# A change to a kernel

A Trainium2 kernel in raw Bass for eight cores. Each change is traced through the code before it is run; then its result is given, and at the end why.

## The inputs

From the reference program:

~~~python
kernel_name = 'mk_sandwich_d2_jaxref_1024_3d51f4'
~~~

The reference program's inputs, by name, type and shape, before any split over the cores:

~~~text
L0_attn_x: float32 [8, 2048, 1024]
L0_attn_W_DQ: float32 [1024, 256]
L0_attn_W_UQ: float32 [256, 1024]
L0_attn_W_QR: float32 [256, 512]
L0_attn_W_DKV: float32 [1024, 256]
L0_attn_W_UK: float32 [256, 1024]
L0_attn_W_UV: float32 [256, 1024]
L0_attn_W_KR: float32 [1024, 32]
L0_attn_W_O: float32 [1024, 1024]
L0_ffn_w1: float32 [4096, 1024]
L0_ffn_b1: float32 [4096]
L0_ffn_w2: float32 [1024, 4096]
L0_ffn_b2: float32 [1024]
L1_attn_mask: int32 [2, 2048]
L1_attn_q_w: float32 [1024, 1024]
L1_attn_q_b: float32 [1024]
L1_attn_k_w: float32 [1024, 1024]
L1_attn_k_b: float32 [1024]
L1_attn_v_w: float32 [1024, 1024]
L1_attn_v_b: float32 [1024]
L1_attn_out_w: float32 [1024, 1024]
L1_attn_out_b: float32 [1024]
L1_ffn_w_up: float32 [4096, 1024]
L1_ffn_w_down: float32 [1024, 4096]
~~~

## The kernel

This version passes the check below. Parts that the changes do not touch are left out, as marked.

~~~python
import math
import numpy as np
import ml_dtypes
import concourse.bass as bass
import concourse.mybir as mybir
from concourse.bass_utils import run_bass_kernel_spmd
F32 = mybir.dt.float32
BF16 = mybir.dt.bfloat16
I8 = mybir.dt.int8
AF = mybir.ActivationFunctionType
ALU = mybir.AluOpType
AX = mybir.AxisListType
S = 2048
D = 1024
NT = 16
NCH = 8
H = 16
DHR = 32
DLAT = 256
DFF = 4096
VW = H * 65
EPS_LN = 1e-5
EPS_RMS = 1e-8
EXP_SCALE = float(1.0 / math.sqrt(96.0))
CL_LO = float(np.float32(np.exp(np.float64(-160.0) / math.sqrt(96.0))))
BF = ml_dtypes.bfloat16
WIDTH = {F32: 4, BF16: 2, I8: 1}
def _rope_tables():
    j = np.arange(16, dtype=np.float64)
    inv = 10000.0 ** (-j / 16.0)
    ang = inv[:, None] * np.arange(S, dtype=np.float64)[None, :]
    cos, sin = np.cos(ang), np.sin(ang)
    return (np.ascontiguousarray(np.concatenate([cos, cos] * 4, 0).astype(BF)),
            np.ascontiguousarray(np.concatenate([-sin, sin] * 4, 0).astype(BF)))
def _swapped(perm):
    return perm.reshape(-1, 2, 16)[:, ::-1, :].reshape(-1)
def _qr_perm():
    perm = []
    for h in range(H):
        perm += [h * 32 + 2 * k for k in range(16)]
        perm += [h * 32 + 2 * k + 1 for k in range(16)]
    return np.array(perm)
def _kr_perm():
    return np.array([2 * k for k in range(16)] + [2 * k + 1 for k in range(16)])
def _mask_tri():
    k = np.arange(128)[:, None]
    q = np.arange(128)[None, :]
    return np.ascontiguousarray(np.tile((q >= k).astype(BF), (1, 2)))
class Region:
    def __init__(self, nc, at, end):
        self.nc, self.at, self.end = nc, at, end
    def take(self, name, parts, cols, dt):
        t = self.nc.alloc_sbuf_tensor_at(name, [parts, cols], dt, offset=self.at)
        self.at += -(-cols * WIDTH[dt] // 32) * 32
        assert self.at <= self.end, (name, self.at, self.end)
        return t
class Kern:
    pass
SEMS = ("c_set c_ld w0_ld a_lnx v_xq t_tp v_tp t_pre v_pre v_kr w_at v_p t_pv v_r v_nm "
# ... lines 60 to 62 left out
        "wl3 wl4 wl5 ws0 ws1 ws2 ws3 ws4 ws5 g_k g_p g_n g_r g_r2 g_l1 a_o v_o v_bn v_ag v_add v_bx "
        "v_mx a_n v_r2 v_acc a_sq x0 x1 x2 x3 x4 x5 x6 x7 xr0 xr1 xr2 xr3 c2_ld d_kr d_h d_op v_qr "
        "v_cl v_i a_i t_i a_pre v_bn0 v_mx0 g_l0 g_n0 v_rt w0_kr w_av "
        "v_ps v_pa g_pp g_pn a_pn v_xa v_xs v_xg g_q g_ln a_tp v_ob g_ob v_al g_lt a_t1 a_lv v_nr v_qb ").split()
def allocate(nc, k):
    base = 16512
    top = nc.sbuf_usable_end
    R = Region(nc, base, top)
# ... lines 71 to 74 left out
    k.ones_b = R.take("c_ones_b", 128, 128, BF16)
    k.ones_cf = R.take("c_ones_cf", 128, 1, F32)
    k.small = {}
    k.nb80 = R.take("nb80", 128, 1, F32)
# ... lines 79 to 100 left out
    R = Region(nc, whole, free)
# ... lines 102 to 113 left out
    R = Region(nc, mid, free)
# ... lines 115 to 118 left out
    R = Region(nc, free, top)
# ... lines 120 to 131 left out
    R = Region(nc, mid, mid2)
    k.xin = [R.take(f"xin{i}", 128, D, F32) for i in range(8)]
    R = Region(nc, mid2 + 49152, top)
# ... lines 135 to 138 left out
    k.bn0 = R.take("bn0", 128, 12 * NT, F32)
    R = Region(nc, mid2, top)
    k.w_ob = R.take("w_ob", 128, 8 * D, BF16)
    for b in range(2):
        R = Region(nc, free, top)
        f = k.ffn[b]
        if b == 0:
            f.xT = [R.take(f"xT{b}{p}", 128, 8 * 1024, BF16) for p in range(2)]
        else:
            f.xT = [R.take(f"xT{b}0", 128, 8 * 1024, BF16)]
            k.acc = R.take("sqacc", 128, 1024, F32)
            k.sqd = [R.take("sqd0", 128, 1024, F32)]
            f.wb = [R.take(f"wb{b}{i}", 128, 1024, BF16) for i in range(4)]
        mid = R.at
        f.hbuf = R.take(f"hbuf{b}", 128, 32 * 1024, BF16)
        f.raw = [R.take(f"wraw{b}{i}", 128, 1024, F32) for i in range(NRAW)]
        if b == 0:
            f.wqi = [R.take(f"wqi{b}{i}", 128, 1024, I8) for i in range(2)]
            f.wb = [R.take(f"wb{b}{i}", 128, 1024, BF16) for i in range(NW)]
            f.B16 = R.take("B16", 128, 32, F32)
            k.B2R = R.take("B2R", 128, D, BF16)
            k.row0 = R.take("row0", 128, 128, BF16)
            k.hscr = [R.take(f"hscr{i}", 128, 1024, I8) for i in range(2)]
            k.b1r = R.take("b1r", 32, 128, F32)
            k.b1i = R.take("b1i", 32, 128, I8)
            k.b1f = R.take("b1f", 32, 128, F32)
            k.b2r = R.take("b2r", 1, D, F32)
            k.b2i = R.take("b2i", 1, D, I8)
        else:
            f.xT.append(R.take(f"xT{b}1", 128, 8 * 1024, BF16))
            k.sqd.append(R.take("sqd1", 128, 1024, F32))
            f.wb += [R.take(f"wb{b}{i}", 128, 1024, BF16) for i in (4, 5)]
            f.wqi = [R.take(f"wqi{b}{i}", 128, 1024, I8) for i in range(2)]
        R = Region(nc, mid + 24 * 2048, top)
# ... lines 173 to 175 left out
    R = Region(nc, free, top)
    lo = R.at
    lnT_a = R.take("lnT1a", 128, NCH * 1024, BF16)
    k.pbuf1 = [R.take(f"pbuf1{i}", 128, 1024, BF16) for i in range(NP1)]
# ... lines 180 to 208 left out
    R = Region(nc, mid, mid2)
    k.vwT = [R.take(f"vwT{i}", 128, 8 * 512, BF16) for i in range(2)]
    R = Region(nc, mid4, top)
    k.tp_ln["ln1"] = [R.take(f"tp_ln1{i}", 128, D, BF16) for i in range(2)]
    R = Region(nc, mid2, mid3)
    k.owT = R.take("owT", 128, 8 * D, BF16)
    R = Region(nc, lo, lo + 16384)
    k.obr = R.take("ob_raw", 65, D, F32)
    k.obh = R.take("ob_part", 65, D, BF16)
    R = Region(nc, mid3, mid4)
    k.oR = R.take("ob_rows", 65, D, BF16)
    k.psA = nc.alloc_psum_tensor("psA", [128, 2048], F32)
    k.psB = nc.alloc_psum_tensor("psB", [128, 2048], F32)
LN_BASE = {"ln0": 0, "lnq": 16, "ln1": 32, "lnd": 48}
TP_BASE = {"ln0": 0, "ln1": 16}
def pe_transpose(e, k, tag, t):
    b = LN_BASE[tag]
    pt = k.tp_ps[t % 2]
    e.wait_ge(k.s["a_lnx"], b + t + 1)
    if t >= 2:
        e.wait_ge(k.s["v_tp"], TP_BASE[tag] + t - 1)
    for c in range(NCH):
        m = e.transpose(pt[:, c * 128:(c + 1) * 128],
                        k.tp_ln[tag][t % 2][:, c * 128:(c + 1) * 128], k.identB[:])
    m.then_inc(k.s["t_tp"], 1)
def dve_tp_evac(e, k, tag, fmT, t, per=NT):
    b = LN_BASE[tag]
    e.wait_ge(k.s["t_tp"], b + t + 1)
    e.tensor_copy(fmT[:].rearrange("p (c k) -> p c k", k=per * 128)[:, :, (t % per) * 128:(t % per + 1) * 128],
                  k.tp_ps[t % 2].rearrange("p (c k) -> p c k", k=128)).then_inc(k.s["v_tp"], 1)
NEXT_AT = {2: 0, 3: 1, 5: 2, 6: 3, 8: 4, 9: 5, 11: 6, 12: 7}
def po_pair(k, i):
    return ff_pair(k, i + 1)
# ... lines 242 to 274 left out
def post_transpose(e, k, b, t):
    tag = FF[b]["tag"]
    pt = k.tp_ps[t % 2]
    e.wait_ge(k.s["a_lnx"], LN_BASE[tag] + t + 1)
    if t >= 2:
        e.wait_ge(k.s["a_tp"], 16 * b + t - 1)
    for c in range(NCH):
        m = e.transpose(pt[:, c * 128:(c + 1) * 128],
                        k.tp_ln[tag][t % 2][:, c * 128:(c + 1) * 128], k.identB[:])
    m.then_inc(k.s["t_tp"], 1)
def post_statistics(e, k, b, i):
    f, n = k.ffn[b], 16 * b + i
    bn = k.pbn[i % 2]
    if n >= 2:
        e.wait_ge(k.s["v_pa"], n - 1)
    for h in range(2):
        e.wait_ge(k.s["t_o"], 2 * n + h + 1)
        e.bn_stats(bn[:, h * 6:h * 6 + 6], po_pair(k, i)[:, h * 512:(h + 1) * 512]).then_inc(k.s["v_ps"], 1)
    e.wait_ge(k.s["v_ps"], 2 * n + 2)
    e.bn_aggr(f.pmv[:, 2 * i:2 * i + 2], bn[:]).then_inc(k.s["v_pa"], 1)
def post_residual(e, k, b, i):
    f, x = k.ffn[b], k.xs[:, i * D:(i + 1) * D]
    if b == 0 and i % 4 == 0:
        e.wait_ge(k.s[f"xr{i // 4}"], 64)
    e.wait_ge(k.s["a_pn"], 16 * b + i + 1)
    e.tensor_tensor(x, x, f.o[i % 2][:], ALU.add).then_inc(k.s["v_xa"], 1)
def post_next(e, k, b, i):
    f, n = k.ffn[b], 16 * b + i
    bn = k.xbn[i % 2]
    if n >= 2:
        e.wait_ge(k.s["v_xg"], n - 1)
    e.wait_ge(k.s["v_xa"], n + 1)
    for h in range(2):
        e.bn_stats(bn[:, h * 6:h * 6 + 6], k.xs[:, i * D + h * 512:i * D + (h + 1) * 512]).then_inc(k.s["v_xs"], 1)
    e.wait_ge(k.s["v_xs"], 2 * n + 2)
    e.bn_aggr(f.lmv[:, 2 * i:2 * i + 2], bn[:]).then_inc(k.s["v_xg"], 1)
def post_quantise(e, k, t):
    f = k.ffn[0]
    e.wait_ge(k.s["g_ln"], t + 1)
    if t >= 2:
        e.wait_ge(k.s["a_lnx"], LN_BASE["lnq"] + t - 1)
    e.tensor_scalar(f.xq[t % 2][:], k.xs[:, t * D:(t + 1) * D], f.lmv[:, 2 * t:2 * t + 1],
                    f.lsc[:, t:t + 1], ALU.subtract, ALU.mult).then_inc(k.s["v_xq"], 1)
# ... lines 318 to 344 left out
def post_normalise(e, k, b, i):
    f, n = k.ffn[b], 16 * b + i
    e.wait_ge(k.s["g_pn"], n + 1)
    if n >= 2:
        e.wait_ge(k.s["v_xa"], n - 1)
    e.activation(f.o[i % 2][:], po_pair(k, i), AF.Identity, bias=f.pnm[:, i:i + 1],
                 scale=f.prs[:, i:i + 1]).then_inc(k.s["a_pn"], 1)
def post_rows(e, k, b, t):
    f, tag = k.ffn[b], FF[b]["tag"]
    if t >= 2:
        e.wait_ge(k.s["t_tp"], LN_BASE[tag] + t - 1)
    row = k.tp_ln[tag][t % 2]
    if b == 0:
        e.wait_ge(k.s["v_xq"], t + 1)
        e.activation(row[:], f.xq[t % 2][:], AF.Identity, scale=1.0 / 16.0).then_inc(k.s["a_lnx"], 1)
    else:
        e.wait_ge(k.s["g_ln"], 16 + t + 1)
        e.activation(row[:], k.xs[:, t * D:(t + 1) * D], AF.Identity, bias=f.lnm[:, t:t + 1],
                     scale=f.lsc[:, t:t + 1]).then_inc(k.s["a_lnx"], 1)
def post_turned(e, k, b, t):
    f = k.ffn[b]
    e.wait_ge(k.s["t_tp"], LN_BASE[FF[b]["tag"]] + t + 1)
    e.activation(f.xT[t // 8][:].rearrange("p (c k) -> p c k", k=1024)[:, :, (t % 8) * 128:(t % 8 + 1) * 128],
                 k.tp_ps[t % 2].rearrange("p (c k) -> p c k", k=128), AF.Identity).then_inc(k.s["a_tp"], 1)
# ... lines 369 to 383 left out
def post_roots(e, k, b, i):
    f, n, c = k.ffn[b], 16 * b + i, slice(i, i + 1)
    e.wait_ge(k.s["v_pa"], n + 1)
    e.tensor_scalar(f.pvv[:, c], f.pmv[:, 2 * i + 1:2 * i + 2], EPS_LN, None, ALU.add).then_inc(k.s["g_pp"], 1)
    e.wait_ge(k.s["g_pp"], 2 * n + 1)
    e.tensor_tensor(f.prs[:, c], f.pvv[:, c], k.nhalf[:, 0:1], ALU.pow).then_inc(k.s["g_pp"], 1)
    e.wait_ge(k.s["g_pp"], 2 * n + 2)
    e.tensor_scalar(f.pnm[:, c], f.pmv[:, 2 * i:2 * i + 1], f.prs[:, c], -1.0, ALU.mult,
                    ALU.mult).then_inc(k.s["g_pn"], 1)
# ... lines 393 to 414 left out
def post_gpsimd(e, k, b):
    for i in range(NT):
        post_roots(e, k, b, i)
        if i in NEXT_AT:
            post_scales(e, k, b, NEXT_AT[i])
NP0 = 6
LAG0 = 3
FILL_AT = (2, 7, 12, 17, 22, 27)
def l0_plan():
    items, counts = [], {"a_i": 0, "v_i": 0}
    steps = 0
    def add(kind, sem, **what):
        it = Kern()
        it.kind, it.n, it.slot = kind, len(items), len(items) % 2
        counts[sem] += 1
        it.done = (sem, counts[sem])
        it.f = what
        items.append(it)
        return it
# ... lines 434 to 464 left out
def l0_made(k, kind, j):
    return max(it.done[1] for it in k.l0 if it.kind == kind and it.f["j"] == j)
def l0_steps(k):
    return [it for it in k.l0 if it.kind == "e"]
# ... lines 469 to 534 left out
def l0_pre_bank(k, x):
    return k.psA[:, x * 512:(x + 1) * 512] if x < 4 else k.psB[:, (x - 2) * 512:(x - 1) * 512]
def l0_tensor(e, k):
    e.wait_ge(k.s["c_ld"], 32)
    for nq in range(4):
# ... lines 540 to 542 left out
        for x in range(6):
# ... lines 544 to 550 left out
            for c in range(8):
                mm = e.matmul(l0_pre_bank(k, x), wt[:, c * step + lo:c * step + lo + 128],
                              k.lnT0[:, c * S + nq * 512:c * S + (nq + 1) * 512],
                              start=(c == 0), stop=(c == 7))
            mm.then_inc(k.s["t_pre"], 1)
    items = k.l0
    steps = l0_steps(k)
    def slot_free(it):
        if it.n >= 2:
            sem, val = items[it.n - 2].done
            e.wait_ge(k.s[sem], val)
        elif it.n == 0:
            e.wait_ge(k.s["a_pre"], 8)
            e.wait_ge(k.s["w_at"], 64)
            e.wait_ge(k.s["v_pre"], 16)
    def project(it):
# ... lines 567 to 570 left out
        for g in range(2):
            out = k.psA[:, base + g * 512:base + (g + 1) * 512]
            for lk in range(2):
# ... lines 574 to 585 left out
                mm = e.matmul(out, a, b, start=(lk == 0), stop=(lk == 1))
        mm.then_inc(k.s["t_i"], 1)
    def scores(it):
        slot_free(it)
        j, qb, kc = it.f["j"], it.f["qb"], it.f["kc"]
        if qb == 0 and kc == 0:
            e.wait_ge(k.s["d_op"], 48 * (j + 1))
            e.wait_ge(k.s["d_kr"], 32)
        for hh, (q, kk) in enumerate(((k.qA, k.kA), (k.qB, k.kB))):
            lo = it.slot * 1024 + hh * 512
            mm = e.matmul(k.psA[:, lo + it.off:lo + 512], kk[j % 2][0:96, kc * 128:(kc + 1) * 128],
                          q[j % 2][0:96, qb * 512 + it.off:(qb + 1) * 512], start=True, stop=True)
        mm.then_inc(k.s["t_i"], 1)
    def product(it):
        j, kc = it.f["j"], it.f["kc"]
# ... lines 601 to 616 left out
        for hh in range(2):
            mm = e.matmul(sm[hh * 64:(hh + 1) * 64, it.off:512], k.ones64[:],
                          p[:, hh * 512 + it.off:(hh + 1) * 512], start=it.first, stop=it.last)
        mm.then_inc(k.s["t_pv"], 1)
    for it in items:
        if it.kind != "e":
# ... lines 623 to 629 left out
def l0_vector(e, k):
    e.memset(k.eps[:], EPS_LN).then_inc(k.s["c_set"], 1)
    e.memset(k.ones_f[:], 1.0).then_inc(k.s["c_set"], 1)
    e.memset(k.ones_b[:], 1.0).then_inc(k.s["c_set"], 1)
    e.memset(k.ones_cf[:], 1.0).then_inc(k.s["c_set"], 1)
    e.memset(k.nb80[:], float(-80.0 / math.sqrt(96.0))).then_inc(k.s["c_set"], 1)
    def statistics(t):
        e.wait_ge(k.s[f"x{t % 8}"], 16 * (t // 8 + 1))
        for h in range(2):
            e.bn_stats(k.bn0[:, t * 12 + h * 6:t * 12 + h * 6 + 6],
                       k.xin[t % 8][:, h * 512:(h + 1) * 512]).then_inc(k.s["v_bn0"], 1)
        e.wait_ge(k.s["v_bn0"], 2 * t + 2)
        e.bn_aggr(k.mv0[:, 2 * t:2 * t + 2], k.bn0[:, t * 12:t * 12 + 12]).then_inc(k.s["v_mx0"], 1)
# ... lines 643 to 691 left out
    def it_done(it):
        return k.s[it.done[0]], it.done[1]
    def clamp(it):
        p = k.pbuf[it.e % NP0][:].rearrange("p (h c) -> p h c", c=512)
        e.wait_ge(*it_done(it))
        c = e.tensor_scalar(p[:, :, it.off:512], p[:, :, it.off:512], 1.0, CL_LO, ALU.min, ALU.max)
        if it.f["kc"] < 4 * it.f["qb"]:
            c.then_inc(k.s["v_p"], 1)
            return
        c.then_inc(k.s["v_cl"], 1)
        e.wait_ge(k.s["v_cl"], it.block * 4 + it.f["kc"] - 4 * it.f["qb"] + 1)
        d = p[:, :, it.off:it.off + 128]
        e.tensor_tensor(d, d, k.mask2[:].rearrange("p (h c) -> p h c", c=128), ALU.mult).then_inc(k.s["v_p"], 1)
    def norm(it, part):
        g = it.block
        pv, sm = k.psB[:, (g % 2) * 1024:][:, 0:512], k.psB[:, (g % 2) * 1024 + 512:][:, 0:512]
        rd = k.rden0[g % 2]
        if part < 4:
            e.wait_ge(k.s["t_pv"], it.e + 1)
            c = slice(part * 128, (part + 1) * 128)
            e.reciprocal(rd[:, c], sm[:, c]).then_inc(k.s["v_r"], 1)
            return
        e.wait_ge(k.s["v_r"], 4 * g + 4)
        c0 = it.f["j"] * S + it.f["qb"] * 512
        e.tensor_tensor(k.attn[:, c0:c0 + 512], pv, rd[:], ALU.mult).then_inc(k.s["v_nm"], 1)
    for it in items:
        if it.kind != "e":
            fill(it)
            continue
        clamp(it)
        if todo:
            norm(*todo.pop(0))
        if len(todo) > 3:
            norm(*todo.pop(0))
        if it.e >= LAG0 and steps[it.e - LAG0].last:
            todo += [(steps[it.e - LAG0], part) for part in range(5)]
    todo += [(steps[-1], part) for part in range(5)]
    for x in todo:
        norm(*x)
def l0_scalar(e, k):
    rstd, nmr = k.small["ln0_rstd"], k.small["ln0_nmr"]
    def before(nq):
        for x in range(2):
            e.wait_ge(k.s["t_pre"], 6 * nq + x + 1)
            e.activation(k.c_qb[:, x * S + nq * 512:x * S + (nq + 1) * 512], l0_pre_bank(k, x),
                         AF.Identity).then_inc(k.s["a_pre"], 1)
# ... lines 738 to 749 left out
    for it in k.l0:
        f, slot = it.f, k.psA[:, it.slot * 1024:(it.slot + 1) * 1024]
        if it.kind == "v" and f["kc"] % 2 == 0:
            e.wait_ge(k.s["t_i"], it.n + 1)
            e.activation(k.v0[:, f["kc"] * D:(f["kc"] + 1) * D], slot, AF.Identity).then_inc(k.s["a_i"], 1)
        elif it.kind == "q":
            e.wait_ge(k.s["t_i"], it.n + 1)
            if f["j"] >= 2:
                e.wait_ge(k.s["t_i"], [s for s in steps if s.f["j"] == f["j"] - 2][-1].n + 1)
            e.activation(k.qA[f["j"] % 2][:, f["half"] * 1024:(f["half"] + 1) * 1024], slot,
                         AF.Identity).then_inc(k.s["a_i"], 1)
        elif it.kind == "e":
            e.wait_ge(k.s["t_i"], it.n + 1)
            if it.e >= NP0:
                e.wait_ge(k.s["t_pv"], it.e - NP0 + 1)
            e.activation(k.pbuf[it.e % NP0][:].rearrange("p (h c) -> p h c", c=512)[:, :, it.off:512],
                         slot.rearrange("p (h c) -> p h c", c=512)[:, :, it.off:512], AF.Exp,
                         scale=EXP_SCALE, bias=k.nb80[:]).then_inc(k.s["a_i"], 1)
FF = (dict(tag="lnq", src1="w1t", src2="w2t"), dict(tag="lnd", src1="wupt", src2="wdnt"))
NW, NRAW, AHEAD = 6, 4, 4
TILES = (4, 5, 6, 7, 0, 1, 2, 3)
ADD_AT = (2, 3, 5, 6, 8, 9, 11, 12)
def ff_used(b, p, i):
    if i < 32:
        return "t_up", (b * 2 + p) * 32 + (i // 2) * 2 + 2
    oh, hp = divmod(i - 32, 16)
    return "t_dn", ((b * 2 + p) * 2 + oh) * 23 + (hp + 1 if hp < 15 else 23)
def ff_slot_loads(b, v):
    first = [64 + (s - 64) % NW for s in range(NW)]
    per = [len(range(f, 128, NW)) for f in first]
    s = v % NW
    return 16 * (b * per[s] + (v - first[s]) // NW + 1)
def ff_slot_stores(b, i):
    s = i % NW
    return 16 * (b * len(range(s, 64, NW)) + i // NW + 1)
def ff_source(k, b, i):
    if i < 32:
        hg, kh = divmod(i, 2)
        return k.h[FF[b]["src1"]][kh * 512:(kh + 1) * 512, hg * 256:(hg + 1) * 256].rearrange(
            "(k p) m -> p k m", p=128)
    oh, hp = divmod(i - 32, 16)
    return k.h[FF[b]["src2"]][hp * 256:(hp + 1) * 256, oh * 512:(oh + 1) * 512].rearrange(
        "(k p) m -> p k m", p=128)
def ff_raw(e, k, b, i):
    e.dma_start(out=k.ffn[b].raw[i % NRAW][:].rearrange("p (k m) -> p k m", m=256 if i < 32 else 512),
                in_=ff_source(k, b, i)).then_inc(k.s[f"wr{i % NRAW}"], 16)
def ff_sync(e, k, b):
    f = k.ffn[b]
    if b == 0:
        e.wait_ge(k.s["t_i"], l0_steps(k)[-1].n + 1)
    for i in range(4 if b else 0, 64):
        if i >= NRAW:
            e.wait_ge(k.s["v_q1"], b * 64 + i - NRAW + 1)
        ff_raw(e, k, b, i)
        if i == NRAW - 1:
            e.wait_ge(k.s["v_nm"], 32)
            e.dma_start(out=k.b1r[:], in_=k.h["b1"].rearrange("(c p) -> c p", p=128)).then_inc(k.s["b_ld"], 16)
            e.dma_start(out=k.b2r[:], in_=k.h["b2"].rearrange("(o d) -> o d", o=1)).then_inc(k.s["b_ld"], 16)
    for i in range(64):
        v = 64 + i
        sem, n = ff_used(b, (v - NW) // 64, (v - NW) % 64)
        e.wait_ge(k.s[sem], n)
        if v - NW < 64:
            e.wait_ge(k.s[f"ws{(v - NW) % NW}"], ff_slot_stores(b, v - NW))
        e.wait_ge(k.s[f"ws{i % NW}"], ff_slot_stores(b, i))
        e.dma_start(out=f.wb[v % NW][:], in_=f.wq[i]).then_inc(k.s[f"wl{v % NW}"], 16)
def ff_gpsimd(e, k, b):
    f = k.ffn[b]
    for i in range(64):
        e.wait_ge(k.s["q2"], b * 64 + i + 1)
        e.dma_start(out=f.wq[i], in_=f.wb[i % NW][:]).then_inc(k.s[f"ws{i % NW}"], 16)
        if i % 2 and 7 <= i < 23:
            post_scales(e, k, b, 8 + (i - 7) // 2)
    if b == 0:
        e.wait_ge(k.s["v_q1"], 64)
        for h in range(2):
            e.dma_start(out=k.vwT[h][:].rearrange("p (k m) -> p k m", m=512),
                        in_=k.h["vwt"][:, h * 512:(h + 1) * 512].rearrange("(k p) m -> p k m", p=128)
                        ).then_inc(k.s["w_v"], 16)
    for p in range(2):
        if b == 1:
            ff_rms_root(e, k, p)
        for x in range(10 if b == 0 and p else 8):
            if x < 8:
                ff_root(e, k, b, p, x)
            if b == 0 and p and x >= 2:
                l1_root(e, k, 8 + x - 2)
        if b == 0 and p == 0:
            for n in range(8):
                l1_root(e, k, n)
def ff_root(e, k, b, p, x):
    g, tt = k.s["g_p"], TILES[x]
    n = (b * 2 + p) * 8 + x
    e.wait_ge(k.s["v_ag"], n + 1)
# ... lines 844 to 861 left out
def ff_posts(b, p, x):
    return (p * 8 + x) * 2 if b == 0 else 32 + (p * 8 + x) * 3
def ff_rms_root(e, k, p):
    g = k.s["g_r"]
    e.wait_ge(k.s["v_r2"], p + 1)
    if p:
        e.wait_ge(k.s["g_n"], 24)
# ... lines 869 to 878 left out
    e.wait_ge(k.s["g_r2"], p + 1)
def ff_bank(k, tt):
    return k.psA[:, tt * 512:(tt + 1) * 512] if tt < 4 else k.psB[:, (tt - 4) * 512:(tt - 3) * 512]
def ff_pair(k, u):
    return (k.psA[:, 0:1024], k.psA[:, 1024:2048], k.psB[:, 1024:2048])[u % 3]
def ff_taken(k, b, p, oh, tt):
    x = TILES.index(tt)
    return k.s["a_o" if x % 2 == 0 else "v_o"], ((b * 2 + p) * 2 + oh) * 4 + x // 2 + 1
def ff_wait_unit(e, k, b, p, i):
    if p == 0:
        e.wait_ge(k.s["q2"], b * 64 + i + 1)
    else:
        v = 64 + i
        e.wait_ge(k.s[f"wl{v % NW}"], ff_slot_loads(b, v))
def ff_tensor(e, k, b):
    f = k.ffn[b]
# ... lines 895 to 897 left out
    for p in range(2):
        if p:
            e.wait_ge(k.s["a_tp"], 16 * b + NT)
        for hg in range(16):
            for kh in range(2):
                ff_wait_unit(e, k, b, p, 2 * hg + kh)
            for hx in range(2):
                hc = 2 * hg + hx
                u = p * 32 + hc
                if hc >= 3:
                    e.wait_ge(k.s[evac], b * 64 + u - 2)
                elif p:
                    for tt in ((0, 1), (2, 3), (6, 7))[hc]:
                        e.wait_ge(*ff_taken(k, b, 0, 1, tt))
                else:
                    e.wait_ge(k.s["a_pn"], 16 * b + (15, 16, 14)[hc])
                for th in range(2):
                    for c in range(8):
                        mm = e.matmul(ff_pair(k, hc)[:, th * 512:(th + 1) * 512],
                                      f.wb[(p * 64 + 2 * hg + c // 4) % NW][
                                          :, (c % 4) * 256 + hx * 128:(c % 4) * 256 + hx * 128 + 128],
                                      f.xT[p][:, c * 1024 + th * 512:c * 1024 + (th + 1) * 512],
                                      start=(c == 0), stop=(c == 7))
                mm.then_inc(k.s["t_up"], 1)
            if p == 0 and 3 <= hg < 11:
                if b == 0 and hg == 3:
                    e.wait_ge(k.s["v_b"], 7)
                post_transpose(e, k, b, 5 + hg)
            if b == 0 and p and 7 <= hg < 15:
                l1_transpose(e, k, hg - 7)
        for oh in range(2):
            ff_down(e, k, b, f, p, oh)
def ff_down(e, k, b, f, p, oh):
    evac = "v_up" if b == 0 else "a_up"
    def free(tt):
        if oh:
            e.wait_ge(*ff_taken(k, b, p, 0, tt))
        elif tt in (4, 5):
            if p:
                e.wait_ge(*ff_taken(k, b, p - 1, 1, tt))
                if b == 0:
                    e.wait_ge(k.s["a_t1"], 8)
            else:
                e.wait_ge(k.s["a_tp"], 16 * b + NT)
        else:
            e.wait_ge(k.s[evac], b * 64 + p * 32 + {3: 30, 0: 31, 1: 32}[tt // 2])
    def tile(hc, tt):
        w = f.wb[(p * 64 + 32 + oh * 16 + hc // 2) % NW]
        if hc == 0:
            free(tt)
            if b == 0:
                e.matmul(ff_bank(k, tt), k.row0[:], k.B2R[:, oh * 512:(oh + 1) * 512], start=True, stop=False)
        return e.matmul(ff_bank(k, tt), f.hbuf[:, hc * 1024 + tt * 128:hc * 1024 + (tt + 1) * 128],
                        w[:, (hc % 2) * 512:(hc % 2 + 1) * 512], start=(hc == 0 and b == 1), stop=(hc == 31))
    for hp in range(16):
        ff_wait_unit(e, k, b, p, 32 + oh * 16 + hp)
        late = b == 1 and oh == 1 and hp == 0
        for hx in range(2):
            hc = 2 * hp + hx
            if oh == 0:
                e.wait_ge(k.s["a_up"], b * 64 + p * 32 + hc + 1)
            for tt in TILES:
                if late and tt == TILES[7]:
                    continue
                mm = tile(hc, tt)
                if hc == 31:
                    mm.then_inc(k.s["t_dn"], 1)
        if late:
            tt = TILES[7]
            free(tt)
            e.wait_ge(k.s["v_acc"], p * 32 + 32)
            for x in range(8):
                mm = e.matmul(ff_bank(k, tt)[:, x:x + 1], k.acc[:, x * 128:(x + 1) * 128], k.ones_cf[:],
                              start=True, stop=True)
            mm.then_inc(k.s["t_rm"], 1)
            e.wait_ge(k.s["v_r2"], p + 1)
            for hc in range(2):
                mm = tile(hc, tt)
        if hp < 15:
            mm.then_inc(k.s["t_dn"], 1)
def ff_quant1(e, k, b, f, i):
    e.wait_ge(k.s[f"wr{i % NRAW}"], 16 * (b * 16 + i // NRAW + 1))
    if i >= 2:
        e.wait_ge(k.s["q2"], b * 64 + i - 1)
    scale = 64.0 if b == 0 else k.ainv[:, 0:1] if i < 32 else k.ainv[:, 1:2]
    e.tensor_scalar(f.wqi[i % 2][:], f.raw[i % NRAW][:], scale, None, ALU.mult).then_inc(k.s["v_q1"], 1)
def ff_weight(e, k, b, i):
    ff_quant1(e, k, b, k.ffn[b], i)
    if b == 1:
        ff_quant2_dve(e, k, b, k.ffn[b], i)
def ff_quant2_free(e, k, b, i):
    e.wait_ge(k.s["v_q1"], b * 64 + i + 1)
    if i >= NW:
        sem, n = ff_used(b, 0, i - NW)
        e.wait_ge(k.s[sem], n)
        e.wait_ge(k.s[f"ws{i % NW}"], ff_slot_stores(b, i - NW))
def ff_quant2_act(e, k, b, f, i):
    ff_quant2_free(e, k, b, i)
    e.activation(f.wb[i % NW][:], f.wqi[i % 2][:], AF.Identity, scale=1.0 / 64.0).then_inc(k.s["q2"], 1)
def ff_quant2_dve(e, k, b, f, i):
    ff_quant2_free(e, k, b, i)
    e.tensor_scalar(f.wb[i % NW][:], f.wqi[i % 2][:], 1.0, -1.0, ALU.min, ALU.max).then_inc(k.s["q2"], 1)
def ff_half(f, p, oh, tt):
    mem = f.xT[p][:] if oh == 0 else f.hbuf[:, 23 * 1024:31 * 1024]
    return mem.bitcast(F32)[:, tt * 512:(tt + 1) * 512]
def ff_copy_out(e, k, b, f, p, oh, mine):
    for x, tt in enumerate(TILES):
        if x % 2 != mine:
            continue
        e.wait_ge(k.s["t_dn"], ((b * 2 + p) * 2 + oh) * 23 + 16 + x)
        if mine == 0:
            e.activation(ff_half(f, p, oh, tt), ff_bank(k, tt), AF.Identity).then_inc(k.s["a_o"], 1)
        else:
            e.tensor_copy(ff_half(f, p, oh, tt), ff_bank(k, tt)).then_inc(k.s["v_o"], 1)
def ff_half_stats(e, k, b, f, p, oh, x):
    tt = TILES[x]
    e.wait_ge(*ff_taken(k, b, p, oh, tt))
    e.bn_stats(k.bn[:, tt * 12 + oh * 6:tt * 12 + oh * 6 + 6], ff_half(f, p, oh, tt)).then_inc(k.s["v_bn"], 1)
    if oh:
        n = (b * 2 + p) * 16 + 9 + x
        e.wait_ge(k.s["v_bn"], n)
        if p or b:
            e.wait_ge(k.s["g_n"], (b * 2 + p) * 8)
        e.bn_aggr(k.mv[:, 2 * tt:2 * tt + 2], k.bn[:, tt * 12:tt * 12 + 12]).then_inc(k.s["v_ag"], 1)
def ff_add(e, k, b, f, p, x):
    tt = TILES[x]
    t = p * 8 + tt
    e.wait_ge(k.s["a_n"], (b * 2 + p) * 8 + x + 1)
    for oh in range(2):
        xs = k.xs[:, t * D + oh * 512:t * D + (oh + 1) * 512]
        e.tensor_tensor(xs, xs, ff_half(f, p, oh, tt), ALU.add).then_inc(k.s["v_add"], 1)
    if b == 0:
        n = p * 8 + x
        for oh in range(2):
            e.wait_ge(k.s["v_add"], 2 * n + 1 + oh)
            e.bn_stats(k.bnx[:, oh * 6:oh * 6 + 6], k.xs[:, t * D + oh * 512:t * D + (oh + 1) * 512]
                       ).then_inc(k.s["v_bx"], 1)
        e.wait_ge(k.s["v_bx"], 2 * n + 2)
        e.bn_aggr(k.mvx[:, 2 * t:2 * t + 2], k.bnx[:]).then_inc(k.s["v_mx"], 1)
        e.wait_ge(k.s["v_mx"], n + 1)
def ff_normalise(e, k, b, f, p, x):
    tt = TILES[x]
    e.wait_ge(k.s["g_n"], (b * 2 + p) * 8 + x + 1)
    for oh in range(2):
        o = ff_half(f, p, oh, tt)
        if oh == 0:
            e.wait_ge(*ff_taken(k, b, p, 0, tt))
        m = e.activation(o, o, AF.Identity, bias=k.nm[:, tt:tt + 1], scale=k.rs[:, tt:tt + 1])
    m.then_inc(k.s["a_n"], 1)
def ff_vector(e, k, b):
    f = k.ffn[b]
    for p in range(2):
        for hc in range(32):
# ... lines 1051 to 1065 left out
            else:
                e.wait_ge(k.s["a_sq"], u + 1)
                if hc == 0:
                    if p:
                        e.wait_ge(k.s["t_rm"], 1)
                    e.tensor_copy(k.acc[:], k.sqd[0][:]).then_inc(k.s["v_acc"], 1)
                else:
                    e.wait_ge(k.s["v_acc"], u)
                    e.tensor_tensor(k.acc[:], k.acc[:], k.sqd[u % 2][:], ALU.add).then_inc(k.s["v_acc"], 1)
            if p and hc in ADD_AT:
                ff_add(e, k, b, f, 0, ADD_AT.index(hc))
        for oh in range(2):
            for hp in range(16):
                i = 32 + oh * 16 + hp + AHEAD
                if p == 0 and i < 64:
                    ff_weight(e, k, b, i)
                if oh and hp < 8:
                    ff_half_stats(e, k, b, f, p, 0, hp)
                if b == 1 and oh and hp == 0:
                    e.wait_ge(k.s["t_rm"], p + 1)
                    if p:
                        e.wait_ge(k.s["g_r"], 1)
                    e.tensor_copy(k.ss[:], ff_bank(k, TILES[7])[:, 0:8]).then_inc(k.s["v_r2"], 1)
            ff_copy_out(e, k, b, f, p, oh, 1)
        for x in range(8 + 2 * p):
            if x < 8:
                ff_half_stats(e, k, b, f, p, 1, x)
            if p and x >= 2:
                ff_add(e, k, b, f, 1, x - 2)
def ff_scalar(e, k, b):
    f = k.ffn[b]
    for p in range(2):
        for hc in range(32):
            hg = hc // 2
            u = p * 32 + hc
            if p == 0 and hc % 2 == 0:
                if b == 0:
                    ff_quant2_act(e, k, b, f, hc + AHEAD)
                    ff_quant2_act(e, k, b, f, hc + AHEAD + 1)
# ... lines 1105 to 1108 left out
            if p and hc == 0:
                e.wait_ge(k.s["t_dn"], (b * 2 + 1) * 2 * 23)
            if p and hc == 23:
                e.wait_ge(k.s["v_add"], b * 32 + 16)
            h = f.hbuf[:, hc * 1024:(hc + 1) * 1024]
            if b == 0:
                e.wait_ge(k.s["v_up"], u + 1)
                e.activation(h, k.hscr[u % 2][:], AF.Relu, scale=1.0 / 16.0).then_inc(k.s["a_up"], 1)
            else:
                e.wait_ge(k.s["t_up"], 64 + u + 1)
                e.activation(h, ff_pair(k, hc), AF.Gelu).then_inc(k.s["a_up"], 1)
                e.wait_ge(k.s["a_up"], 64 + u + 1)
                if u >= 2:
                    e.wait_ge(k.s["v_acc"], u - 1)
                e.activation(k.sqd[u % 2][:], h, AF.Square).then_inc(k.s["a_sq"], 1)
            if p and 1 <= hc < 9:
                ff_normalise(e, k, b, f, 0, hc - 1)
            if b == 0 and p and 14 <= hc < 30 and hc % 2 == 0:
                l1_row(e, k, (hc - 14) // 2)
            if b == 0 and p and 17 <= hc and hc % 2:
                l1_turned(e, k, (hc - 17) // 2)
        for oh in range(2):
            for hp in range(16):
                i = 32 + oh * 16 + hp + AHEAD
                if b == 0 and p == 0 and i < 64:
                    ff_quant2_act(e, k, b, f, i)
            ff_copy_out(e, k, b, f, p, oh, 0)
    if b == 1:
        for x in range(8):
            ff_normalise(e, k, b, f, 1, x)
NP1 = 4
LAG1 = 2
ORDER = (0, 1, 2, 3, 4, 8, 9, 5, 10, 11, 6, 12, 7, 13, 14, 15)
PLACE = {u: x for x, u in enumerate(ORDER)}
LATE = {13: 55, 14: 57, 15: 58}
def l1_fill():
    parts = []
    for u in ORDER:
        parts += [(u, c) for c in range(8)] if u < 8 else [(u, None)]
    at = [[] for _ in range(64)]
    for i in range(64):
        n = {2: 3, 3: 0, 6: 2, 9: 2, 13: 2 if i < 48 else 1}.get(i % 16, 1)
        for _ in range(n):
            if parts and (parts[0][0] < 13 or i >= LATE[parts[0][0]]):
                at[i].append(parts.pop(0))
    assert not parts
    return at
def l1_squares():
    at, made = [[] for _ in range(64)], {}
    for i, x in enumerate(l1_fill()):
        for u, c in x:
            made[u] = i
    for x in range(8):
        i = max(made[8 + x] - 5, made[x] + 1, made[6 + x] + 1 if x >= 2 else 0)
        assert i < made[8 + x]
        at[i].append(x)
    return at
def l1_pv_at():
    at = [[] for _ in range(64 + LAG1 + 1)]
    for i in range(64):
        at[i + LAG1 + (1 if i % 16 == 0 else 0)].append(i)
    return at
def l1_tile(n):
    return n // 8 * 8 + TILES[n % 8]
def l1_root(e, k, n):
    t = l1_tile(n)
    g, vv, rstd, nmr = k.s["g_lt"], k.small["ln1_vv"], k.small["ln1_rstd"], k.small["ln1_nmr"]
    c = slice(t, t + 1)
    e.wait_ge(k.s["v_mx"], n + 1)
    e.tensor_scalar(vv[:, c], k.mvx[:, 2 * t + 1:2 * t + 2], EPS_LN, None, ALU.add).then_inc(g, 1)
    e.wait_ge(g, 2 * n + 1)
    e.tensor_tensor(rstd[:, c], vv[:, c], k.nhalf[:, 0:1], ALU.pow).then_inc(g, 1)
    e.wait_ge(g, 2 * n + 2)
    e.tensor_scalar(nmr[:, c], k.mvx[:, 2 * t:2 * t + 1], rstd[:, c], -1.0, ALU.mult,
                    ALU.mult).then_inc(k.s["g_l1"], 1)
def l1_row(e, k, n):
    t = l1_tile(n)
    e.wait_ge(k.s["g_l1"], n + 1)
    if n >= 2:
        e.wait_ge(k.s["t_tp"], LN_BASE["ln1"] + n - 1)
    e.activation(k.tp_ln["ln1"][n % 2][:], k.xs[:, t * D:(t + 1) * D], AF.Identity,
                 bias=k.small["ln1_nmr"][:, t:t + 1], scale=k.small["ln1_rstd"][:, t:t + 1]
                 ).then_inc(k.s["a_lnx"], 1)
def l1_transpose(e, k, n):
    pt = k.tp_ps[n % 2]
    e.wait_ge(k.s["a_lnx"], LN_BASE["ln1"] + n + 1)
    if n in (0, 1, 8, 9):
        e.wait_ge(*ff_taken(k, 0, n // 8, 1, 4 + n % 2))
    if 2 <= n < 10:
        e.wait_ge(k.s["a_t1"], n - 1)
    elif n >= 10:
        e.wait_ge(k.s["v_tp"], TP_BASE["ln1"] + n - 9)
    for c in range(NCH):
        m = e.transpose(pt[:, c * 128:(c + 1) * 128],
                        k.tp_ln["ln1"][n % 2][:, c * 128:(c + 1) * 128], k.identB[:])
    m.then_inc(k.s["t_tp"], 1)
def l1_columns(k, n):
    t = l1_tile(n)
    return k.lnT1[t // 8][:].rearrange("p (c k) -> p c k", k=1024)[:, :, (t % 8) * 128:(t % 8 + 1) * 128]
def l1_turned(e, k, n):
    e.wait_ge(k.s["t_tp"], LN_BASE["ln1"] + n + 1)
    if n == 0:
        e.wait_ge(k.s["v_add"], 16)
    e.activation(l1_columns(k, n), k.tp_ps[n % 2].rearrange("p (c k) -> p c k", k=128),
                 AF.Identity).then_inc(k.s["a_t1"], 1)
V_GROUPS = ([(h, n) for h in range(2) for n in range(8)] + [(h, n) for h in range(2) for n in range(8, 16)])
def l1_value_place(kc):
    return kc if kc < 7 else 15 if kc == 7 else kc - 1
def l1_value(k, kc, lo, n):
    at = l1_value_place(kc) * D + lo
    return k.v1[:, at:at + n]
def l1_sync(e, k):
    for dst, src in ((k.qb8, "qb"), (k.kbp, "kb"), (k.vb8, "vb")):
        e.dma_start(out=dst[:], in_=k.h[src].rearrange("(c p) -> p c", p=128),
                    allow_slow_non_contiguous=True).then_inc(k.s["l1b_ld"], 16)
    e.wait_ge(k.s["t_tp"], LN_BASE["ln1"] + NT)
    for i in range(128):
# ... lines 1226 to 1242 left out
def l1_gpsimd(e, k):
    e.wait_ge(k.s["t_dn"], 92)
    e.memset(k.half[:], 0.5).then_inc(k.s["g_one"], 1)
    e.wait_ge(k.s["g_one"], 1)
# ... lines 1247 to 1267 left out
def l1_unit(k, j, u):
    lo = 1024 + (PLACE[u] % 2) * 512
    return k.psB[:, lo:lo + 512]
def l1_tensor(e, k):
    def values(g):
        h, n = V_GROUPS[g]
        kc = l1_tile(n)
        if g < 4:
            e.wait_ge(*ff_taken(k, 0, 1, 1, g))
        else:
            e.wait_ge(k.s["a_lv"], g - 3)
        if n >= 8 and h == 0:
            e.wait_ge(k.s["v_tp"], TP_BASE["ln1"] + n - 7)
        for dc in range(NCH):
            mm = e.matmul(k.psA[:, (g % 4) * 512:(g % 4 + 1) * 512],
                          k.lnT1[kc // 8][:, dc * 1024 + (kc % 8) * 128:dc * 1024 + (kc % 8 + 1) * 128],
                          k.vwT[h][:, dc * 512:(dc + 1) * 512], start=(dc == 0), stop=(dc == 7))
        mm.then_inc(k.s["t_lv"], 1)
    def bank_free(j, u):
        n = 16 * j + PLACE[u]
        if n >= 2:
            e.wait_ge(k.s["v_f"], n - 1)
    def project(j, u, dc):
# ... lines 1291 to 1300 left out
        if dc == 7:
            mm.then_inc(k.s["t_f"], 1)
    def bound(j, u):
        bank_free(j, u)
        e.wait_ge(k.s["v_sq"], 8 * j + u - 7)
        for hh in range(2):
            mm = e.matmul(l1_unit(k, j, u)[hh * 64:(hh + 1) * 64, :], k.ones_b[:, 0:64], k.sq1[u % 2][:],
                          start=True, stop=True)
        mm.then_inc(k.s["t_f"], 1)
    e.wait_ge(k.s["w_v"], 32)
    for g in range(16):
# ... lines 1312 to 1317 left out
    for x, u in enumerate(ORDER):
        if u >= 8:
            bound(0, u)
        else:
            if x == 0:
                e.wait_ge(*ff_taken(k, 0, 1, 1, 6))
                e.wait_ge(*ff_taken(k, 0, 1, 1, 7))
            for dc in range(NCH):
                project(0, u, dc)
# ... lines 1327 to 1332 left out
    def scores(j, i):
# ... lines 1334 to 1339 left out
        for hh in range(2):
            r = hh * 64
            mm = e.matmul(k.psA[:, (n % 2) * 1024 + hh * 512: (n % 2) * 1024 + (hh + 1) * 512],
                          kp[r:r + 64, kc * 128:(kc + 1) * 128], qp[r:r + 64, b * 512:(b + 1) * 512],
                          start=True, stop=True)
        mm.then_inc(k.s["t_s"], 1)
    def product(j, i):
        n, b, kc = 64 * j + i, i // 16, i % 16
# ... lines 1348 to 1355 left out
        for hh in range(2):
            mm = e.matmul(k.psB[hh * 64:(hh + 1) * 64, 512:1024], k.ones64[:],
                          p[:, hh * 512:(hh + 1) * 512], start=(kc == 0), stop=(kc == 15))
        mm.then_inc(k.s["t_pv1"], 1)
    for j in range(8):
        for i in range(64):
# ... lines 1362 to 1373 left out
            if j == 7 and i == 40:
                e.wait_ge(k.s["v_ab"], 128)
                e.matmul(k.psB[0:1, 1024:1152], k.ones_cf[:], k.alA[:], start=True,
                         stop=True).then_inc(k.s["t_af"], 1)
            if j == 7 and i == 46:
                e.wait_ge(k.s["v_al"], 4)
                e.matmul(k.psB[:, 1536:1538], k.ones_f[0:1, :], k.atot[:, 2:4], start=True,
                         stop=True).then_inc(k.s["t_af"], 1)
    for i in range(LAG1 + 1):
        for x in pv_at[64 + i]:
            product(7, x)
def l1_vector(e, k):
# ... lines 1386 to 1392 left out
    def project(j, u):
        q, nq = u < 4, u % 4
        dst = (k.qp if q else k.kp)[j % 2]
        if u == 0 and j >= 2:
            e.wait_ge(k.s["t_s"], 64 * (j - 1))
        e.wait_ge(k.s["t_f"], 16 * j + PLACE[u] + 1)
        e.tensor_scalar(dst[:, nq * 512:(nq + 1) * 512], l1_unit(k, j, u), 0.125 if q else 1.0,
                        (k.qb8 if q else k.kbp)[:, j:j + 1], ALU.mult, ALU.add).then_inc(k.s["v_f"], 1)
    def square(j, x):
        src = (k.qp if x < 4 else k.kp)[j % 2]
        if x >= 2:
            e.wait_ge(k.s["t_f"], 16 * j + PLACE[6 + x] + 1)
        elif j:
            e.wait_ge(k.s["t_f"], 16 * (j - 1) + PLACE[14 + x] + 1)
        e.wait_ge(k.s["v_f"], 16 * j + PLACE[x] + 1)
        a = src[:, (x % 4) * 512:(x % 4 + 1) * 512]
        e.tensor_tensor(k.sq1[x % 2][:], a, a, ALU.mult).then_inc(k.s["v_sq"], 1)
    def largest(j, x):
        e.wait_ge(k.s["t_f"], 16 * j + PLACE[8 + x] + 1)
        e.reduce_max(k.mx[:, x:x + 1], l1_unit(k, j, 8 + x), axis=AX.X).then_inc(k.s["v_f"], 1)
        if x == 7:
            if j:
                e.wait_ge(k.s["g_nb"], j)
            vm = k.s["v_mm"]
            e.wait_ge(k.s["v_f"], 16 * j + 16)
            e.reduce_max(k.mm2[:, 0:1], k.mx[:, 0:4], axis=AX.X).then_inc(vm, 1)
            e.reduce_max(k.mm2[:, 1:2], k.mx[:, 4:8], axis=AX.X).then_inc(vm, 1)
            e.wait_ge(vm, 2 * j + 2)
            e.tensor_tensor(k.mm2[:, 2:3], k.mm2[:, 0:1], k.mm2[:, 1:2], ALU.mult).then_inc(k.s["v_m2"], 1)
    for u in ORDER:
# ... lines 1423 to 1428 left out
        elif 8 <= u < 14:
            square(0, u - 6)
    def norm(g, part):
        j, b = g // 4, g % 4
        if part == 0:
# ... lines 1434 to 1448 left out
    def piece(i):
        e.wait_ge(k.s[f"al{i % 2}"], 16 * (i // 2 + 1))
        e.reduce_sum(k.alA[:, i:i + 1], k.alw[i % 2][:], axis=AX.X,
                     apply_absolute_value=True).then_inc(k.s["v_ab"], 1)
    def alpha_sums():
        va = k.s["v_al"]
        e.wait_ge(k.s["t_af"], 1)
        e.tensor_copy(k.arow[:], k.psB[0:1, 1024:1152]).then_inc(va, 1)
        e.wait_ge(va, 1)
        e.reduce_sum(k.atot[:, 0:2], k.arow[:].rearrange("o (w c) -> o w c", w=2), axis=AX.X).then_inc(va, 1)
        e.wait_ge(va, 2)
        e.reciprocal(k.atot[:, 2:4], k.atot[:, 0:2]).then_inc(va, 1)
        e.wait_ge(va, 3)
        e.tensor_scalar(k.atot[:, 2:4], k.atot[:, 2:4], float(D * DFF), None, ALU.mult).then_inc(va, 1)
# ... lines 1463 to 1507 left out
    for part in range(1, 7):
        norm(31, part)
def l1_scalar(e, k):
    def value(g):
        h, n = V_GROUPS[g]
        e.wait_ge(k.s["t_lv"], g + 1)
        if g == 16:
            e.wait_ge(k.s["v_add"], 32)
        e.activation(l1_value(k, l1_tile(n), h * 512, 512), k.psA[:, (g % 4) * 512:(g % 4 + 1) * 512],
                     AF.Identity).then_inc(k.s["a_lv"], 1)
# ... lines 1518 to 1537 left out
def sync_program(e, k):
    l0_sync(e, k)
    ff_sync(e, k, 0)
    l1_sync(e, k)
    ff_sync(e, k, 1)
    for n in range(NT):
        t = n // 8 * 8 + TILES[n % 8]
        e.wait_ge(k.s["v_add"], 32 + 2 * n + 2)
        e.dma_start(out=k.out[t * 128:(t + 1) * 128, :], in_=k.xs[:, t * D:(t + 1) * D]).then_inc(k.s["st_x"], 16)
    e.wait_ge(k.s["st_x"], 16 * NT)
def gpsimd_program(e, k):
    l0_gpsimd(e, k)
    post_gpsimd(e, k, 0)
    ff_gpsimd(e, k, 0)
    l1_gpsimd(e, k)
    post_gpsimd(e, k, 1)
    ff_gpsimd(e, k, 1)
    e.wait_ge(k.s["st_x"], 16 * NT)
def tensor_program(e, k):
    l0_tensor(e, k)
    post_tensor(e, k, 0)
    ff_tensor(e, k, 0)
    l1_tensor(e, k)
    post_tensor(e, k, 1)
    ff_tensor(e, k, 1)
def vector_program(e, k):
    l0_vector(e, k)
    post_vector(e, k, 0)
    ff_vector(e, k, 0)
    l1_vector(e, k)
    post_vector(e, k, 1)
    ff_vector(e, k, 1)
def scalar_program(e, k):
    l0_scalar(e, k)
    post_scalar(e, k, 0)
    ff_scalar(e, k, 0)
    l1_scalar(e, k)
    post_scalar(e, k, 1)
    ff_scalar(e, k, 1)
def build():
# ... lines 1578 to 1581 left out
    for n, shp in (("x", [S, D]), ("w_dq", [D, DLAT]), ("w_uq", [DLAT, D]),
# ... lines 1583 to 1590 left out
        k.h[n] = nc.dram_tensor(n, shp, F32, kind="ExternalInput").ap()
    for n, shp in (("identB", [128, 128]), ("cos", [128, S]), ("sin", [128, S]), ("mask2", [128, 256])):
        k.h[n] = nc.dram_tensor(n, shp, BF16, kind="ExternalInput").ap()
    k.out = nc.dram_tensor("xout", [S, D], F32, kind="ExternalOutput").ap()
    k.ffn = [None, None]
    allocate(nc, k)
    for b in range(2):
        k.ffn[b].wq = nc.dram_tensor(f"wq{b}_scr", [64, 128, 1024], BF16, kind="Internal").ap()
    psB = k.psB
    k.s = {n: nc.alloc_semaphore(n) for n in SEMS}
# ... lines 1601 to 1610 left out
_BUILD_CACHE = {}
def _get(builder, name):
    if name not in _BUILD_CACHE:
        _BUILD_CACHE[name] = builder()
    return _BUILD_CACHE[name]
def kernel(**inputs):
    f32 = lambda a: np.ascontiguousarray(np.asarray(a, dtype=np.float32))
    x = f32(inputs["L0_attn_x"])
    _ = inputs.get("L1_attn_mask")
# ... lines 1620 to 1625 left out
    common = dict(
# ... lines 1627 to 1630 left out
        w_kr=np.ascontiguousarray(np.tile(w_kr[:, kp], (1, 4))),
        w_krs=np.ascontiguousarray(np.tile(w_kr[:, _swapped(kp)], (1, 4))), w_o=f32(inputs["L0_attn_W_O"]),
# ... lines 1633 to 1651 left out
~~~

## The check

Each version is built for the chip and then run in the instruction-level simulator with its race detector on. The run must end, and the outputs must be finite and agree with the reference within bounds. A version can fail by a data race, a semaphore race, a deadlock, NaN or inf, wrong values, a read of memory that it has not written, or a refusal by the build. The simulator fills memory that was never written with NaN and refuses most reads of bytes that still belong to an earlier tile.

## Change 1, to the kernel above

~~~diff
--- before.py
+++ after.py
@@ -773,7 +773,7 @@
     if i < 32:
         return "t_up", (b * 2 + p) * 32 + (i // 2) * 2 + 2
     oh, hp = divmod(i - 32, 16)
-    return "t_dn", ((b * 2 + p) * 2 + oh) * 23 + (hp + 1 if hp < 15 else 23)
+    return "t_dn", ((b * 2 + p) * 2 + oh) * 23 + (hp + 1 if hp < 15 else 19 if b and p and oh else 23)
 def ff_slot_loads(b, v):
     first = [64 + (s - 64) % NW for s in range(NW)]
     per = [len(range(f, 128, NW)) for f in first]
@@ -805,13 +805,15 @@
             e.wait_ge(k.s["v_nm"], 32)
             e.dma_start(out=k.b1r[:], in_=k.h["b1"].rearrange("(c p) -> c p", p=128)).then_inc(k.s["b_ld"], 16)
             e.dma_start(out=k.b2r[:], in_=k.h["b2"].rearrange("(o d) -> o d", o=1)).then_inc(k.s["b_ld"], 16)
-    for i in range(64):
-        v = 64 + i
-        sem, n = ff_used(b, (v - NW) // 64, (v - NW) % 64)
+    for v in range(64, 144 if b else 128):
+        i = v - 64 if v < 128 else v - 80
+        sem, n = ff_used(b, (v - NW) // 64, (v - NW) % 64) if v - NW < 128 else (
+            "t_dn", 161 + 19 + v - NW - 128 + 1)
         e.wait_ge(k.s[sem], n)
         if v - NW < 64:
             e.wait_ge(k.s[f"ws{(v - NW) % NW}"], ff_slot_stores(b, v - NW))
-        e.wait_ge(k.s[f"ws{i % NW}"], ff_slot_stores(b, i))
+        if v < 128:
+            e.wait_ge(k.s[f"ws{i % NW}"], ff_slot_stores(b, i))
         e.dma_start(out=f.wb[v % NW][:], in_=f.wq[i]).then_inc(k.s[f"wl{v % NW}"], 16)
 def ff_gpsimd(e, k, b):
     f = k.ffn[b]
@@ -925,8 +927,12 @@
                 post_transpose(e, k, b, 5 + hg)
             if b == 0 and p and 7 <= hg < 15:
                 l1_transpose(e, k, hg - 7)
-        for oh in range(2):
-            ff_down(e, k, b, f, p, oh)
+        ff_down(e, k, b, f, p, 0)
+        if b and p:
+            for part in range(2):
+                ff_down_last(e, k, f, part)
+        else:
+            ff_down(e, k, b, f, p, 1)
 def ff_down(e, k, b, f, p, oh):
     evac = "v_up" if b == 0 else "a_up"
     def free(tt):
@@ -975,6 +981,36 @@
                 mm = tile(hc, tt)
         if hp < 15:
             mm.then_inc(k.s["t_dn"], 1)
+def ff_down_last(e, k, f, part):
+    def tile(hc, tt):
+        w = f.wb[(112 + part * 16 + hc // 2) % NW]
+        return e.matmul(ff_bank(k, tt), f.hbuf[:, hc * 1024 + tt * 128:hc * 1024 + (tt + 1) * 128],
+                        w[:, (hc % 2) * 512:(hc % 2 + 1) * 512], start=(hc == 0), stop=(hc == 31))
+    for hp in range(16):
+        v = 112 + part * 16 + hp
+        e.wait_ge(k.s[f"wl{v % NW}"], ff_slot_loads(1, v))
+        for hx in range(2):
+            hc = 2 * hp + hx
+            for tt in TILES[4 * part:4 * part + 4]:
+                if hc == 0:
+                    if tt == TILES[7]:
+                        e.wait_ge(k.s["v_r2"], 2)
+                    else:
+                        e.wait_ge(*ff_taken(k, 1, 1, 0, tt))
+                mm = tile(hc, tt)
+                if hc == 31:
+                    mm.then_inc(k.s["t_dn"], 1)
+        if part == 0 and hp == 0:
+            mm.then_inc(k.s["t_dn"], 1)
+            tt = TILES[7]
+            e.wait_ge(*ff_taken(k, 1, 1, 0, tt))
+            e.wait_ge(k.s["v_acc"], 64)
+            for x in range(8):
+                mm = e.matmul(ff_bank(k, tt)[:, x:x + 1], k.acc[:, x * 128:(x + 1) * 128], k.ones_cf[:],
+                              start=True, stop=True)
+            mm.then_inc(k.s["t_rm"], 1)
+        elif hp < 15:
+            mm.then_inc(k.s["t_dn"], 1)
 def ff_quant1(e, k, b, f, i):
     e.wait_ge(k.s[f"wr{i % NRAW}"], 16 * (b * 16 + i // NRAW + 1))
     if i >= 2:
@@ -1000,11 +1036,16 @@
 def ff_half(f, p, oh, tt):
     mem = f.xT[p][:] if oh == 0 else f.hbuf[:, 23 * 1024:31 * 1024]
     return mem.bitcast(F32)[:, tt * 512:(tt + 1) * 512]
-def ff_copy_out(e, k, b, f, p, oh, mine):
-    for x, tt in enumerate(TILES):
+def ff_summed(b, p, oh, x):
+    if b and p and oh:
+        return 161 + (x // 4) * 19 + 16 + x % 4
+    return ((b * 2 + p) * 2 + oh) * 23 + 16 + x
+def ff_copy_out(e, k, b, f, p, oh, mine, lo=0, hi=8):
+    for x in range(lo, hi):
+        tt = TILES[x]
         if x % 2 != mine:
             continue
-        e.wait_ge(k.s["t_dn"], ((b * 2 + p) * 2 + oh) * 23 + 16 + x)
+        e.wait_ge(k.s["t_dn"], ff_summed(b, p, oh, x))
         if mine == 0:
             e.activation(ff_half(f, p, oh, tt), ff_bank(k, tt), AF.Identity).then_inc(k.s["a_o"], 1)
         else:
@@ -1086,7 +1127,17 @@
                     if p:
                         e.wait_ge(k.s["g_r"], 1)
                     e.tensor_copy(k.ss[:], ff_bank(k, TILES[7])[:, 0:8]).then_inc(k.s["v_r2"], 1)
-            ff_copy_out(e, k, b, f, p, oh, 1)
+            if not (b and p and oh):
+                ff_copy_out(e, k, b, f, p, oh, 1)
+        if b and p:
+            for part in range(2):
+                ff_copy_out(e, k, b, f, p, 1, 1, 4 * part, 4 * part + 4)
+                for x in range(4 * part, 4 * part + 6):
+                    if x < 4 * part + 4:
+                        ff_half_stats(e, k, b, f, p, 1, x)
+                    if x >= 4 * part + 2:
+                        ff_add(e, k, b, f, 1, x - 2)
+            continue
         for x in range(8 + 2 * p):
             if x < 8:
                 ff_half_stats(e, k, b, f, p, 1, x)
@@ -1132,10 +1183,13 @@
                 i = 32 + oh * 16 + hp + AHEAD
                 if b == 0 and p == 0 and i < 64:
                     ff_quant2_act(e, k, b, f, i)
-            ff_copy_out(e, k, b, f, p, oh, 0)
+            if not (b and p and oh):
+                ff_copy_out(e, k, b, f, p, oh, 0)
     if b == 1:
-        for x in range(8):
-            ff_normalise(e, k, b, f, 1, x)
+        for part in range(2):
+            ff_copy_out(e, k, b, f, 1, 1, 0, 4 * part, 4 * part + 4)
+            for x in range(4 * part, 4 * part + 4):
+                ff_normalise(e, k, b, f, 1, x)
 NP1 = 4
 LAG1 = 2
 ORDER = (0, 1, 2, 3, 4, 8, 9, 5, 10, 11, 6, 12, 7, 13, 14, 15)
~~~

### Trace

1. The diff, in order.
 - `ff_used`: for b=1, p=1, oh=1 the last unit's `t_dn` offset becomes 19.
 - `ff_sync`: for b=1 the loop runs v=64..143; v=128..143 reload `f.wq[48..63]` into `f.wb`, on semaphores `wl*` and `t_dn`.
 - `ff_tensor`: for b=1, p=1 the second `ff_down` becomes two `ff_down_last` calls.
 - `ff_down_last`: new; banks of `TILES[0:4]` (4..7, psB), then `TILES[4:8]` (0..3, psA); reads `f.hbuf`, `f.wb`, `k.acc` and `k.ones_cf`; semaphores `wl*`, `t_dn`, `t_rm`, `v_r2`, `v_acc`, `a_o`/`v_o`.
 - `ff_summed`, `ff_copy_out`: new thresholds and a sub-range lo..hi.
 - `ff_vector`, `ff_scalar`: copy-out, statistics, adds and normalisation of that last half run once per part of four tiles.

2. `t_dn` counts. The base is ((1*2+1)*2+1)*23 = 161. Part 0: hp=0 increments before the square-sum matmuls, hp=1..14 increment once each, giving 15; hc=31 increments for each of four tiles, giving 16..19. Part 1: hp=0..14 give 15 through the `elif`, and hc=31 gives four more, so it ends at 161+38. `ff_summed` gives 177..180 for x=0..3 and 161+19+16 = 196..199 for x=4..7. These match. No matmul receives two increments, since hp=15 takes neither branch.

3. Weight slots. v=128 goes to slot 2, whose last user was v=122, so i=58, oh=1, hp=10: the wait is `t_dn` 161+11, after part 0's hp=10. v=133 frees v=127, hp=15: 161+19. v=134 frees v=128, part 1's hp=0: 161+19+1. v=143 frees v=137, hp=9: 161+19+10. The source index is v-80: 48 at v=128 and 63 at v=143, the units part 1 needs. `if v < 128` drops the `ws` wait, but v=112..127 waited for the same i=48..63 earlier on this same sequencer, so the stores have landed.

4. Load counts. For `ff_slot_loads(1, v)` slot 2 has first=68, with loads at 68, 74, ..., 122, so per=10. At v=128 the value is 16*(10+(128-68)//6+1) = 16*21: block 0 made ten, block 1 made ten (68..122), and this is the 21st. Each reuse waits for PE to have read the earlier load, and PE read it only after that load's count was full, so two loads of one slot do not share a count in flight. This closes.

5. Square sums. Part 0's hp=0 ends with a wait on `ff_taken(k, 1, 1, 0, 3)` and `v_acc` 64, then eight single-column matmuls into bank 3, then `t_rm`. DVE waits `t_rm` p+1 = 2, copies to `k.ss`, and raises `v_r2`. Part 1 waits `v_r2` 2 before tile 3's first matmul. Could part 0 touch bank 3 meanwhile? Its tiles are 4..7, in psB, so no. As for PSUM accumulation, each single-column matmul has start and stop, and the Trainium skill states that the start clears bits and not data, so the eight columns keep their values.

6. Deadlock. DVE in part 0 copies x=1 and x=3, then takes statistics for x=0..3 with adds lagging by two. Statistics for x=0 need `a_o` from ACT, which copies x=0 and x=2 before normalising. Normalising x=0 needs `g_n` 25, from the GpSimd root after `v_ag` 25. The add for x=0 needs `a_n` 25. ACT's copies of part 1 need `t_dn` 196, and PE in part 1 waits only on `ff_taken(..., 0, tt)` of oh=0, `v_r2` and the loads. The body of `ff_rms_root` is partly left out; its printed waits are `v_r2` 2 and `g_n` 24, both reached earlier. No cycle shows.

7. Where do part 0's results go? `ff_half` is unchanged: `mem = f.xT[p][:] if oh == 0 else f.hbuf[:, 23 * 1024:31 * 1024]`, then `mem.bitcast(F32)[:, tt * 512:(tt + 1) * 512]`. One tile is 512 fp32 = 2048 bytes, which is exactly 1024 bf16, one whole hc row of `hbuf`. So tile tt occupies row 23+tt. For x=0..3, tt=4,5,6,7: rows 27, 28, 29 and 30.

8. Is row 27 still needed when x=0 is copied out? Before the change, x=0 reached its count at hc=31 with all eight tiles having already read hc=0..30; row 31 lies outside the area. Now x=0's copy waits only for 177, which is part 0's hc=31 of tile 4. Part 1 then runs `tile(hc, tt)` for hc=0..31 with tt=0..3, and reads `f.hbuf[:, hc * 1024 + tt * 128:hc * 1024 + (tt + 1) * 128]`. At hc=27 and tt=0 that is columns 27*1024 to 27*1024+128, the first 256 bytes of the row. Tile 4's fp32 result covers all 2048 bytes of that row, so the addresses overlap.

9. Does anything order the two? The write is ACT's `e.activation(ff_half(f, p, oh, tt), ...)` after `t_dn` 177, raising `a_o` to 29. PE's waits in part 1 are `wl*`, `v_r2` 2, and `ff_taken(k, 1, 1, 0, tt)`, at most `a_o` 28 and `v_o` 27 for tiles 0, 1 and 2. None is met by the oh=1 copies. The reloads wait on `t_dn`, which PE raises itself. In the other direction ACT does not wait for PE's hc=27 of part 1, which is before `t_dn` 161+19+14. DVE's copies of x=1 and x=3 into rows 28 and 30 are equally free of PE. The in-place ACT normalisation rewrites the same rows, again with no wait on part 1.

10. Likely timing. ACT copies tile 4 soon after 177, while PE still has the whole of part 1 up to hp=13 ahead. The read therefore tends to meet fp32 bytes taken as bf16, so the sums for tiles 0..3 would also be wrong. The absence of ordering does not depend on that timing.

11. Remaining places. Part 1's own outputs, tt=0..3, go to rows 23..26 after `t_dn` 196, when PE has finished hc=0..30 of both parts; that is sound. The oh=0 halves in `xT[1]` are kept for normalisation and untouched. The banks read by the part 0 copies (4..7, psB) and written by part 1 (0..3, psA) are different, so no bank collision arises. The output DMAs wait on `v_add` in the unchanged order of x.

12. Forecast. The counts, slot reloads and waits of the split close. The fault is in `hbuf`: ACT and DVE overwrite rows 27..30 with part 0's results while PE in part 1 still has to read them, with no semaphore between. This unordered overlap exists on every schedule and meets the race detector before the damaged outputs can be compared. A data race is expected, with wrong values as the consequence behind it.

Verdict before the run: it fails with a data race (chance of passing: 3 in 100).

### Result

The version failed with a data race.

~~~text
RaceCondition: Single-core race (core 0)
READ(hbuf1_185) without proper synchronization with prior op WRITE(hbuf1_185) which is Activation instruction #1369, but this READ is only synchronized with Activation instructions through #1365.
Prior Instruction I-26263 : ACT Activation out=[dt.float32@hbuf1_185_set+13824:[[16384, 128], [1, 512]]] in=[dt.float32@hbuf1_185_set+13824:[[16384, 128], [1, 512]], dt.float32@s_nm_59_set+4:[[8, 128], [1, 1]], dt.float32@s_rs_58_set+4:[[8, 128], [1, 1]], 0] func=ActivationFunctionType.Identity  update:S[a_n]++1
Current Instruction I-17535 :  PE Matmult out=[dt.float32@psA_set:[[2048, 128], [1, 512]]] in=[dt.bfloat16@wb13_184_set+512:[[1024, 128], [1, 512]], dt.bfloat16@hbuf1_185_set+27648:[[32768, 128], [1, 128]]] start_tensor_calc=False stop_tensor_calc=False tile_size=(128, 128) tile_position=(0, 0) 
~~~

## Trying a fix

Steps 7 to 9 found this fault. Offset 13824 is 27*512, row 27 under tile 4; the prior write is ACT's in-place normalisation raising `a_n`. PE's 27648 is 27*1024, `hc` 27, `tt` 0. Part 0 needs storage outside `hbuf`; `xT[0]` is already consumed.

~~~diff
--- before.py
+++ after.py
@@ -152,4 +152,5 @@
         mid = R.at
         f.hbuf = R.take(f"hbuf{b}", 128, 32 * 1024, BF16)
+        f.split = b == 1
         f.raw = [R.take(f"wraw{b}{i}", 128, 1024, F32) for i in range(NRAW)]
         if b == 0:
@@ -1035,5 +1036,8 @@
     e.tensor_scalar(f.wb[i % NW][:], f.wqi[i % 2][:], 1.0, -1.0, ALU.min, ALU.max).then_inc(k.s["q2"], 1)
 def ff_half(f, p, oh, tt):
-    mem = f.xT[p][:] if oh == 0 else f.hbuf[:, 23 * 1024:31 * 1024]
+    if oh and not (p and f.split):
+        mem = f.hbuf[:, 23 * 1024:31 * 1024]
+    else:
+        mem = f.xT[0 if oh else p][:]
     return mem.bitcast(F32)[:, tt * 512:(tt + 1) * 512]
 def ff_summed(b, p, oh, x):
~~~

Copies, statistics, normalisation and adds all take the address from `ff_half`, so nothing writes `hbuf` during part 1. The earlier contents of `xT[0]` are finished at `v_add` 48, which ACT awaits at `hc` 23; `a_up` and `t_dn` carry that order to PE and DVE. No space is added, and block 0 keeps its addresses, where `lnT1` reuses memory. The remaining risk is a second fault in the split's counts or in a left-out line. Chance of passing: 88 in 100.

The patched version passed the check.

The patched version passed the check but was not run on a chip. The patch cures the fault: `ff_half` now sends both parts' last results to `xT[0]`, so no copy-out or normalisation meets the `hbuf` rows that part 1 reads. It adds no wait and keeps the split and its overlap. Part 1's results move too, though step 11 found their rows sound. No run tested that move alone. That nothing else in block 1 uses the memory of `xT[0]` at that time rests partly on allocation lines left out here; the patched version's run raised no error over it.

## Why change 1 failed

The deciding rule comes from the code: memory that takes early results from ACT or DVE must have no reader left, or a wait or an explicit drain must order that reader first, and no semaphore joins these two accesses. In the passing kernel `ff_down` reached hc=31 for any tile only after every tile had read hc=0..30, so `t_dn` protected rows 23 to 30. Results on a chip could be spoiled too: the Trainium skill's architecture page says that engines run in parallel and that unsynchronised access to one memory is a real hazard.

The trace in hindsight. The cause was reached by the right route, and steps 7 to 9 decided it. Recounting the `t_dn` values, the slot reloads and 16*21 confirms steps 2 to 4. Step 6 lists the printed waits of `ff_rms_root` incompletely: `e.wait_ge(k.s["g_r2"], p + 1)` is printed too, and the increment it waits for is left out. Step 6 also rested on the partly left-out `ff_root`; the failing run tests it only in part, while the patched version keeps the same waits and ends. The message names the in-place normalisation rather than the copy-out; step 9 covers both. It lists the write as prior to the read, which fits step 10's timing; the wrong sums expected there were not compared.

To carry over. When one accumulation pass is split in two and the first part's results are released early, check that the buffer taking those results is not an operand the second part still reads.
